# A change to a kernel

A Trainium2 kernel in raw Bass. Each change is traced through the code before it is run; then its result is given, and at the end why.

## The inputs

The reference program's inputs, by name, type and shape:

~~~text
r_dense_features: float32 [2048, 128]
ids: int32 [2048, 26]
tbl_0: float32 [125000, 128]
tbl_1: float32 [12500, 128]
tbl_2: float32 [1000, 128]
tbl_3: float32 [1250, 128]
tbl_4: float32 [1000, 128]
tbl_5: float32 [1000, 128]
tbl_6: float32 [1000, 128]
tbl_7: float32 [12500, 128]
tbl_8: float32 [1250, 128]
tbl_9: float32 [12500, 128]
tbl_10: float32 [1000, 128]
tbl_11: float32 [12500, 128]
tbl_12: float32 [1250, 128]
tbl_13: float32 [1250, 128]
tbl_14: float32 [12500, 128]
tbl_15: float32 [1250, 128]
tbl_16: float32 [1250, 128]
tbl_17: float32 [1250, 128]
tbl_18: float32 [1250, 128]
tbl_19: float32 [12500, 128]
tbl_20: float32 [12500, 128]
tbl_21: float32 [12500, 128]
tbl_22: float32 [1250, 128]
tbl_23: float32 [1000, 128]
tbl_24: float32 [1000, 128]
tbl_25: float32 [1000, 128]
W_top1: float32 [607, 512]
b_top1: float32 [512]
W_top2: float32 [512, 256]
b_top2: float32 [256]
W_top3: float32 [256, 1]
~~~

## The kernel

This version passes the check below. Lines that stand in the diff are not repeated here, as marked.

~~~python
import concourse.bass as bass
from concourse import mybir
from contextlib import ExitStack
BATCH = 2048
# ... lines 5 to 48 stand in the diff
    f32r = mybir.dt.float32r
    i32 = mybir.dt.int32
    ALU = mybir.AluOpType
    RELU = mybir.ActivationFunctionType.Relu
    ctx = ExitStack()
# ... lines 54 to 107 stand in the diff
        dense_stored = sem("dense_stored")
# ... lines 109 to 157 stand in the diff
                sp.dma_start(w1_sb[0:n, 1 + c, :], w1[2 * P + at:2 * P + at + n, :]).then_inc(weights_loaded, 16)
            sp.dma_start(w2_sb[:], w2.rearrange("(c p) n -> p c n", p=P)).then_inc(weights_loaded, 16)
# ... lines 160 to 473 stand in the diff
    from concourse.bass_utils import run_bass_kernel_spmd
    def pair_row(i, j):
        a, b = sorted((ORDER[i], ORDER[j]))
        return P + a * (F - 1) - a * (a - 1) // 2 + b - a - 1
    w1_rows = list(range(P)) + list(range(P + PAIRS, P + PAIRS + P))
    w1_rows += [pair_row(i, j) for i in range(F) for j in range(i + 1, F)]
    ids = np.asarray(inputs["ids"])
    arrays = {
        "dense": np.asarray(inputs["r_dense_features"]),
        "ids_tiles": ids.reshape(BATCH // P, P, NUM_TABLES),
        "ids_rows": ids.T[list(LOOKED_UP)],
        "w1": np.asarray(inputs["W_top1"])[w1_rows],
        "b1": np.asarray(inputs["b_top1"]).reshape(H1C, P).T,
        "w2": np.asarray(inputs["W_top2"]),
        "b2": np.asarray(inputs["b_top2"]).reshape(H2C, P).T,
        "w3": np.asarray(inputs["W_top3"]).reshape(H2C, P).T,
        "identity": np.eye(P, dtype=np.float32),
        "row_numbers": np.arange(ROWS, dtype=np.float32).reshape(KP, KT),
# ... lines 492 to 504 stand in the diff
~~~

## The check

Each version is built for the chip and then run in the instruction-level simulator with its race detector on. The run must end, and the outputs must be finite and agree with the reference within bounds. A version can fail by a data race, a semaphore race, a deadlock, NaN or inf, wrong values, a read of memory that it has not written, or a refusal by the build. The simulator fills memory that was never written with NaN and refuses most reads of bytes that still belong to an earlier tile. The race detector takes semaphore waits and drains, with what follows from them, as order. Queue order serves between TensorE's matmuls and transposes, except in the row-tile case below; on another engine it does not order a compute instruction's write after an earlier compute instruction's read, whatever the distance. It also counts as data races, when nothing orders them, two engines on one PSUM bank and 32-partition quadrant, reads included; two matmuls from different row tiles of one tiling mode into one bank and quadrant; and two Pool instructions in which different Q7 cores both read or both write the same 16 partitions, the cores being counted from each operand's start partition. A wait on an engine's compute instruction covers its earlier compute instructions. Most reads of SBUF or PSUM bytes last written under another tensor's name are refused, padding included.

## Change 1, to the kernel above

~~~diff
--- before.py
+++ after.py
@@ -5,44 +5,39 @@
 P = 128
 NUM_TABLES = 26
 F = NUM_TABLES + 1
-PAIRS = F * (F - 1) // 2
-LOOKED_UP = (2, 4, 5, 6, 10, 23)
+FM = F - 1
+PAIRS = F * FM // 2
+LOOKED_UP = (2, 4, 5, 6, 10, 23, 24)
 GATHERED = tuple(f for f in range(NUM_TABLES) if f not in LOOKED_UP)
 ORDER = (0,) + tuple(1 + f for f in GATHERED + LOOKED_UP)
 X = len(LOOKED_UP)
-NG = len(GATHERED)
-NT = 1 + NG
+NT = 1 + len(GATHERED)
 ROWS = 1000
 KT = 8
 KP = ROWS // KT
+B = 32
 TILES = 4
 GROUPS = BATCH // (P * TILES)
+ALL_TILES = GROUPS * TILES
 GS = P * TILES
-XC = X // 2
+QUADS = P // 4
 PAIR_SAMPLES = 2 * P
+CHUNKS = ((0, 1, 2, 3), (4, 5, 6))
+HALF = 2
 TB = 4
-NB = -(-NT // TB)
+NB = NT // TB
 QB = 4
-GB = P // (4 * QB)
-FS = 32
+GB = QUADS // QB
+ZC = [(c, min(P, PAIRS - c)) for c in range(0, PAIRS, P)]
+PAIR_AT = [sum(FM - k for k in range(i)) for i in range(F)]
 H1, H2 = 512, 256
 H1C, H2C = H1 // P, H2 // P
-ZC = [(c, min(P, PAIRS - c)) for c in range(0, PAIRS, P)]
-CB = [list(range(i, min(i + TB, F - 1))) for i in range(0, F - 1, TB)]
-USE_D = len(CB)
-USE_L1 = USE_D + len(ZC)
-USE_L2 = USE_L1 + H1C
-USE_L3 = USE_L2 + H2C
+USE_L2 = H1C
+USE_L3 = H1C + H2C
 USES = USE_L3 + 1
-PAIR_AT = [sum(F - 1 - k for k in range(i)) for i in range(F)]
-def same_bank_before(use):
-    bank = mlp_bank(use)
-    u = use - 1
-    while (mlp_bank(u) if u >= 0 else mlp_bank(u + USES)) != bank:
-        u -= 1
-    return u
-def mlp_bank(use):
-    return use % 2
+assert NT % TB == 0 and NB % 2 == 1 and sum(len(c) for c in CHUNKS) == X
+def counts(value):
+    return not isinstance(value, int) or value > 0
 def dlrm_kernel(nc, dense, ids_tiles, ids_rows, gathered_tables, looked_up_tables, w1, b1, w2, b2, w3,
                 identity_c, row_numbers_c, out):
     f32 = mybir.dt.float32
@@ -54,54 +49,56 @@
     with ctx:
         def sb(name, shape, dt=f32):
             return ctx.enter_context(nc.sbuf_tensor(name, shape, dt))
+        def bank(name):
+            return ctx.enter_context(nc.psum_tensor(name, [P, 512], f32))
         def sem(name):
             return ctx.enter_context(nc.semaphore(name))
         identity = sb("identity", [P, P])
         row_numbers = sb("row_numbers", [KP, KT])
         indices = sb("indices", [P, TILES, NUM_TABLES], i32)
-        ids_of_chunk = sb("ids_of_chunk", [P, XC * PAIR_SAMPLES], i32)
+        ids = [sb(f"ids{h}", [P, HALF, PAIR_SAMPLES], i32) for h in range(2)]
         rows = sb("rows", [P, 2, NT, P])
         table_hi = sb("table_hi", [KP, X, KT * P], f32r)
         table_lo = sb("table_lo", [KP, X, KT * P], f32r)
-        onehot = sb("onehot", [KP, KT, XC * PAIR_SAMPLES], f32r)
-        rows_t = sb("rows_t", [P, TILES, P, FS])
-        dots = sb("dots", [P, P, F])
-        dense_t = sb("dense_t", [P, 2, 4, P])
-        pairs = sb("pairs", [P, 4, H1])
+        onehot = sb("onehot", [KP, 2, KT, PAIR_SAMPLES], f32r)
+        rows_t = sb("rows_t", [P, TILES, QUADS, 4, B])
+        dots = sb("dots", [P, QUADS, FM])
+        turned = sb("turned", [P, FM, B])
+        pairs = sb("pairs", [P, PAIRS])
         pairs_t = sb("pairs_t", [P, len(ZC), GS])
+        dense_t = sb("dense_t", [P, 2, GS])
+        h1_t = sb("h1_t", [P, H1C, GS])
+        h2_t = sb("h2_t", [P, H2C, GS])
         w1_sb = sb("w1_sb", [P, 1 + len(ZC), H1])
         w2_sb = sb("w2_sb", [P, H1C, H2])
         w3_sb = sb("w3_sb", [P, H2C])
         b1_sb = sb("b1_sb", [P, H1C])
         b2_sb = sb("b2_sb", [P, H2C])
-        y_sb = sb("y_sb", [1, GS])
-        h1_t = pairs
-        h2_t = pairs_t
-        w1_dense2 = pairs_t[:, 0, :]
-        STAGED = 3
-        staged = [dots[:, :, :].rearrange("p q f -> p (q f)")[0:KP, s * KT * P:(s + 1) * KT * P]
-                  for s in range(STAGED)]
-        def bank(name):
-            return ctx.enter_context(nc.psum_tensor(name, [P, 512], f32))
+        y_sb = h2_t[0:1, 0, :]
+        w1_dense2 = pairs_t[:, 2, :]
+        staged = [h1_t[0:KP, 0:2, :].rearrange("p c n -> p (c n)"),
+                  h1_t[0:KP, 2:4, :].rearrange("p c n -> p (c n)"),
+                  pairs_t[0:KP, 0:2, :].rearrange("p c n -> p (c n)")]
+        STAGED = len(staged)
         transpose_banks = [bank(f"transpose_bank{i}") for i in range(2)]
         lookup_banks = [bank(f"lookup_bank{i}") for i in range(2)]
         dots_banks = [bank(f"dots_bank{i}") for i in range(2)]
-        mlp_banks = [bank(f"mlp_bank{i}") for i in range(2)]
+        layer_banks = [bank(f"layer_bank{i}") for i in range(2)]
         identity_loaded = sem("identity_loaded")
         numbers_loaded = sem("numbers_loaded")
         weights_loaded = sem("weights_loaded")
         table_staged = [sem(f"table_staged{s}") for s in range(STAGED)]
         hi_made = sem("hi_made")
         lo_made = sem("lo_made")
-        padding_cleared = sem("padding_cleared")
+        memory_cleared = sem("memory_cleared")
         dense_weights_summed = sem("dense_weights_summed")
         indices_loaded = [sem(f"indices_loaded{t}") for t in range(TILES)]
-        ids_loaded = sem("ids_loaded")
+        ids_loaded = [sem(f"ids_loaded{h}") for h in range(2)]
         dense_loaded = [sem(f"dense_loaded{s}") for s in range(2)]
+        gathers_begun = sem("gathers_begun")
         gathered = [[sem(f"gathered{s}_{b}") for b in range(NB)] for s in range(2)]
-        gathers_begun = sem("gathers_begun")
         onehot_made = sem("onehot_made")
-        lookup_done = sem("lookup_done")
+        looked_up = sem("looked_up")
         lookup_stored = sem("lookup_stored")
         transposed = sem("transposed")
         transposed_stored = sem("transposed_stored")
@@ -109,49 +106,75 @@
         dots_done = sem("dots_done")
         dots_stored_act = sem("dots_stored_act")
         dots_stored_dve = sem("dots_stored_dve")
-        mlp_done = sem("mlp_done")
-        mlp_stored = sem("mlp_stored")
+        dots_turned = sem("dots_turned")
+        pairs_packed = sem("pairs_packed")
+        pairs_transposed = sem("pairs_transposed")
+        pairs_t_stored = sem("pairs_t_stored")
+        layer_done = sem("layer_done")
+        layer_stored = sem("layer_stored")
         out_stored = sem("out_stored")
-        def tile_of(g, t):
-            return g * TILES + t
-        def chunk_end(tile):
-            return (tile + 1) * XC
-        def rows_t_of(tile_slot):
-            return rows_t[:, tile_slot, :, :].rearrange("p s f -> p f s")
+        def looked_up_before(g, t, k=0):
+            return (g * 2 + t // 2) * X + (len(CHUNKS[0]) if t % 2 else 0) + k
+        def lookup_slot(t, k):
+            return looked_up_before(0, t, k) % 2
+        def after(g, t):
+            return (g, t + 1) if t + 1 < TILES else (g + 1, 0)
+        FIRST_STEPS = [(0, 0), (0, 1), (0, 2)]
+        LAST = (GROUPS - 1, TILES - 1)
         block = ctx.enter_context(nc.Block())
         @block.sync
         def _(sp):
-            def load_tile(g, t, first):
-                tile = tile_of(g, t)
-                s = t % 2
-                if not first:
+            def load_indices(g, t):
+                tile = g * TILES + t
+                if counts(tile - 3):
                     sp.wait_ge(transposed, (tile - 3) * NB)
                 sp.dma_start(indices[:, t, :], ids_tiles[bass.ds(tile, 1), :, :].rearrange("a p f -> p (a f)")
                              ).then_inc(indices_loaded[t], 16)
-                if not (first and t < 2):
+            def load_dense(g, t):
+                tile = g * TILES + t
+                if counts(tile - 1):
                     sp.wait_ge(transposed, (tile - 1) * NB)
-                sp.dma_start(rows[:, s, 0, :], dense[bass.ds(tile * P, P), :]).then_inc(dense_loaded[s], 16)
-                if not (first and t == 0):
-                    sp.wait_ge(onehot_made, tile)
-                sp.dma_start(
-                    ids_of_chunk[:, :].rearrange("p (x n) -> p x n", x=XC),
-                    ids_rows[s * XC:(s + 1) * XC, bass.ds(g * GS + (t // 2) * PAIR_SAMPLES, PAIR_SAMPLES)]
-                    .partition_broadcast(P)).then_inc(ids_loaded, 16)
+                sp.dma_start(rows[:, t % 2, 0, :], dense[bass.ds(tile * P, P), :]
+                             ).then_inc(dense_loaded[t % 2], 16)
+            def load_ids(g, t, h):
+                tables = CHUNKS[t % 2][h * HALF:(h + 1) * HALF]
+                before = looked_up_before(g, t)
+                made = before if h else before - len(CHUNKS[(t + 1) % 2]) + HALF
+                if counts(made):
+                    sp.wait_ge(onehot_made, made)
+                sp.dma_start(ids[h][:, 0:len(tables), :],
+                             ids_rows[tables[0]:tables[-1] + 1,
+                                      bass.ds(g * GS + (t // 2) * PAIR_SAMPLES, PAIR_SAMPLES)]
+                             .partition_broadcast(P)).then_inc(ids_loaded[h], 16)
+            def load_tile(g, t):
+                load_indices(g, t)
+                load_ids(g, t, 0)
+                load_ids(g, t, 1)
+                load_dense(g, t)
             def stage_table(x):
+                s = x % STAGED
                 if x >= STAGED:
                     sp.wait_ge(lo_made, x - STAGED + 1)
                 full = KP // 16 * 16
                 src = looked_up_tables[x].rearrange("(p k) d -> p (k d)", k=KT)
-                sp.dma_start(staged[x % STAGED][0:full, :], src[0:full, :]).then_inc(table_staged[x % STAGED], 16)
-                sp.dma_start(staged[x % STAGED][full:KP, :], src[full:KP, :]).then_inc(table_staged[x % STAGED], 16)
-            load_tile(0, 0, True)
+                sp.dma_start(staged[s][0:full, :], src[0:full, :]).then_inc(table_staged[s], 16)
+                sp.dma_start(staged[s][full:KP, :], src[full:KP, :]).then_inc(table_staged[s], 16)
+            load_indices(0, 0)
+            stage_table(0)
+            load_ids(0, 0, 0)
             sp.dma_start(row_numbers[:], row_numbers_c).then_inc(numbers_loaded, 16)
-            for x in range(STAGED):
-                stage_table(x)
+            stage_table(1)
             sp.dma_start(identity[:], identity_c).then_inc(identity_loaded, 16)
-            for x in range(STAGED, X):
-                stage_table(x)
-            load_tile(0, 1, True)
+            load_dense(0, 0)
+            stage_table(2)
+            load_ids(0, 0, 1)
+            stage_table(3)
+            stage_table(4)
+            load_indices(0, 1)
+            stage_table(5)
+            stage_table(6)
+            load_ids(0, 1, 0)
+            load_dense(0, 1)
             sp.dma_start(w1_sb[:, 0, :], w1[0:P, :]).then_inc(weights_loaded, 16)
             sp.dma_start(w1_dense2, w1[P:2 * P, :]).then_inc(weights_loaded, 16)
             for c, (at, n) in enumerate(ZC):
@@ -160,314 +183,369 @@
             sp.dma_start(w3_sb[:], w3).then_inc(weights_loaded, 16)
             sp.dma_start(b1_sb[:], b1).then_inc(weights_loaded, 16)
             sp.dma_start(b2_sb[:], b2).then_inc(weights_loaded, 16)
-            for t in range(2, TILES):
-                load_tile(0, t, True)
+            load_indices(0, 2)
+            load_ids(0, 1, 1)
+            load_ids(0, 2, 0)
+            load_ids(0, 2, 1)
+            load_dense(0, 2)
+            load_tile(0, 3)
             with sp.Fori(1, GROUPS) as g:
                 for t in range(TILES):
-                    load_tile(g, t, False)
+                    load_tile(g, t)
         WEIGHT_LOADS = 2 + len(ZC) + 4
         @block.gpsimd
         def _(pool):
-            def gather_tile(g, t, first):
-                tile = tile_of(g, t)
-                s = t % 2
+            def gather_tile(g, t):
+                tile = g * TILES + t
                 pool.wait_ge(indices_loaded[t], (g + 1) * 16)
-                if not (first and t < 2):
+                if counts(tile - 1):
                     pool.wait_ge(transposed, (tile - 1) * NB)
                 pool.sem_inc(gathers_begun, 1)
                 for n, f in enumerate(GATHERED):
                     nc.gpsimd.indirect_dma_start(
-                        rows[:, s, 1 + n, :], None, gathered_tables[n],
-                        bass.IndirectOffsetOnAxis(indices[:, t, f:f + 1], 0)).then_inc(gathered[s][(1 + n) // TB], 16)
+                        rows[:, t % 2, 1 + n, :], None, gathered_tables[n],
+                        bass.IndirectOffsetOnAxis(indices[:, t, f:f + 1], 0)
+                    ).then_inc(gathered[t % 2][(1 + n) // TB], 16)
             for t in range(TILES):
-                gather_tile(0, t, True)
+                gather_tile(0, t)
             with pool.Fori(1, GROUPS) as g:
                 for t in range(TILES):
-                    gather_tile(g, t, False)
+                    gather_tile(g, t)
         @block.tensor
         def _(pe):
-            def look_up(g, t):
-                tile = tile_of(g, t)
-                pe.wait_ge(onehot_made, tile + 1)
-                for c in range(XC):
-                    x = (t % 2) * XC + c
-                    u = t * XC + c
-                    if not (isinstance(g, int) and g == 0 and u < 2):
-                        pe.wait_ge(lookup_stored, tile * XC + c - 1)
-                    into = lookup_banks[u % 2][:, 0:PAIR_SAMPLES]
-                    ids = onehot[:, :, c * PAIR_SAMPLES:(c + 1) * PAIR_SAMPLES]
-                    for k in range(KT):
-                        for half in (table_hi, table_lo):
-                            last = nc.tensor.matmul(into, half[:, x, k * P:(k + 1) * P], ids[:, k, :],
-                                                    start=(k == 0 and half is table_hi),
-                                                    stop=(k == KT - 1 and half is table_lo))
-                    last.then_inc(lookup_done, 1)
-            def transpose_rows(g, t):
-                tile = tile_of(g, t)
-                s = t % 2
-                pe.wait_ge(dense_loaded[s], (g * 2 + t // 2 + 1) * 16)
-                for b in range(NB):
-                    features = range(b * TB, min(NT, (b + 1) * TB))
-                    pe.wait_ge(gathered[s][b], (g * 2 + t // 2 + 1) * 16 * (len(features) - (b == 0)))
-                    u = t * NB + b
-                    if not (isinstance(g, int) and g == 0 and u < 2):
-                        pe.wait_ge(transposed_stored, tile * NB + b - 1)
-                    for i, f in enumerate(features):
-                        last = nc.tensor.transpose(transpose_banks[u % 2][:, i * P:(i + 1) * P],
-                                                   rows[:, s, f, :], identity[:])
-                    last.then_inc(transposed, 1)
-            def dot_products(g, t, first=False):
-                tile = tile_of(g, t)
+            def transpose_pairs(g, t, step):
+                tile = g * TILES + t
+                pe.wait_ge(pairs_packed, tile + 1)
+                pe.wait_ge(transposed_stored, step * NB - 1)
+                for c, (at, n) in enumerate(ZC):
+                    last = nc.tensor.transpose(transpose_banks[0][0:n, c * P:(c + 1) * P],
+                                               pairs[:, at:at + n], identity[:])
+                last.then_inc(pairs_transposed, 1)
+            def transpose_features(g, t, b):
+                tile = g * TILES + t
+                features = range(b * TB, (b + 1) * TB)
+                if b == 0:
+                    pe.wait_ge(dense_loaded[t % 2], (g * 2 + t // 2 + 1) * 16)
+                    if counts(tile):
+                        pe.wait_ge(transposed_stored, tile * NB)
+                elif b == 1:
+                    if counts(tile - 1):
+                        pe.wait_ge(pairs_t_stored, tile - 1)
+                else:
+                    pe.wait_ge(transposed_stored, tile * NB + b - 1)
+                pe.wait_ge(gathered[t % 2][b], (g * 2 + t // 2 + 1) * 16 * (TB - (b == 0)))
+                into = transpose_banks[(b + 1) % 2]
+                for i, f in enumerate(features):
+                    last = nc.tensor.transpose(into[:, i * P:(i + 1) * P], rows[:, t % 2, f, :], identity[:])
+                last.then_inc(transposed, 1)
+            def look_up(g, t, k):
+                x = CHUNKS[t % 2][k]
+                before = looked_up_before(g, t, k)
+                pe.wait_ge(onehot_made, before + 1)
+                if counts(before - 1):
+                    pe.wait_ge(lookup_stored, before - 1)
+                s = lookup_slot(t, k)
+                for n in range(KT):
+                    for half in (table_hi, table_lo):
+                        last = nc.tensor.matmul(lookup_banks[s][:, 0:PAIR_SAMPLES],
+                                                half[:, x, n * P:(n + 1) * P], onehot[:, s, n, :],
+                                                start=(n == 0 and half is table_hi),
+                                                stop=(n == KT - 1 and half is table_lo))
+                last.then_inc(looked_up, 1)
+            def dot_products(g, t):
+                tile = g * TILES + t
                 pe.wait_ge(transposed_stored, (tile + 1) * NB)
-                pe.wait_ge(lookup_stored, (tile - t % 2 + 2) * XC)
-                quads = rows_t[:, t, :, :].rearrange("p (q j) f -> p q j f", j=4)
+                pe.wait_ge(lookup_stored, (g * 2 + t // 2 + 1) * X)
                 for i in range(GB):
-                    if not (first and i < 2):
+                    if counts(tile * GB + i - 1):
                         pe.wait_ge(dots_stored_act, tile * GB + i - 1)
                         pe.wait_ge(dots_stored_dve, tile * GB + i - 1)
                     for b in range(QB):
-                        quad = quads[:, i * QB + b, :, :]
-                        last = nc.tensor.matmul(dots_banks[i % 2][:, b * 4 * F:(b + 1) * 4 * F],
-                                                quad.rearrange("p j f -> p (j f)"), quad[:, :, 0:F],
-                                                start=True, stop=True)
+                        quad = rows_t[:, t, i * QB + b, :, :]
+                        last = nc.tensor.matmul(dots_banks[i % 2][0:3 * B + FM, b * 4 * FM:(b + 1) * 4 * FM],
+                                                quad.rearrange("p j f -> p (j f)")[:, 1:1 + 3 * B + FM],
+                                                quad[:, :, 0:FM], start=True, stop=True)
                     last.then_inc(dots_done, 1)
-            def claim(g, use):
-                before = same_bank_before(use)
-                if before >= 0:
-                    pe.wait_ge(mlp_stored, g * USES + before + 1)
-                return mlp_banks[mlp_bank(use)]
-            def stage_c(g):
-                pe.wait_ge(dots_stored_act, (g + 1) * TILES * GB)
-                pe.wait_ge(dots_stored_dve, (g + 1) * TILES * GB)
-                for n, features in enumerate(CB):
-                    into = claim(g, n)
-                    for k, i in enumerate(features):
-                        last = nc.tensor.transpose(into[:, k * P:(k + 1) * P], dots[:, :, i], identity[:])
-                    last.then_inc(mlp_done, 1)
-            def stage_d(g):
-                pe.wait_ge(mlp_stored, g * USES + USE_D)
-                for c, (at, n) in enumerate(ZC):
-                    into = claim(g, USE_D + c)
-                    for j in range(4):
-                        last = nc.tensor.transpose(into[0:n, j * P:(j + 1) * P], pairs[:, j, at:at + n],
-                                                   identity[:])
-                    last.then_inc(mlp_done, 1)
-            def layer_1(g):
-                pe.wait_ge(mlp_stored, g * USES + USE_L1)
-                pe.wait_ge(dense_stored, (g + 1) * TILES)
-                for m in range(H1C):
-                    into = claim(g, USE_L1 + m)
-                    nc.tensor.matmul(into[:], w1_sb[:, 0, m * P:(m + 1) * P],
-                                     dense_t[:, bass.ds(g % 2, 1), :, :].rearrange("p g j q -> p (g j q)"),
+            def step(g, t, look_ups=True):
+                ahead = range(len(CHUNKS[(t + 1) % 2])) if look_ups else ()
+                transpose_features(g, t, 0)
+                transpose_features(g, t, 1)
+                for k in ahead:
+                    look_up(*after(g, t), k)
+                    for b in {0: (2, 3), 1: (4,)}.get(k, ()):
+                        transpose_features(g, t, b)
+            def layer_1(g, outputs, at=0, n=GS, banks_used=0):
+                for m in outputs:
+                    use = g * USES + banks_used + m
+                    if m >= 2 or banks_used:
+                        pe.wait_ge(layer_stored, use - 1)
+                    into = layer_banks[(banks_used + m) % 2][:, 0:n]
+                    nc.tensor.matmul(into, w1_sb[:, 0, m * P:(m + 1) * P],
+                                     dense_t[:, bass.ds(g % 2, 1), at:at + n].rearrange("p g s -> p (g s)"),
                                      start=True, stop=False)
-                    for c, (_, n) in enumerate(ZC):
-                        last = nc.tensor.matmul(into[:], w1_sb[0:n, 1 + c, m * P:(m + 1) * P],
-                                                pairs_t[0:n, c, :], start=False, stop=(c == len(ZC) - 1))
-                    last.then_inc(mlp_done, 1)
-            def layer_2(g):
-                pe.wait_ge(mlp_stored, g * USES + USE_L2)
+                    for c, (_, k) in enumerate(ZC):
+                        last = nc.tensor.matmul(into, w1_sb[0:k, 1 + c, m * P:(m + 1) * P],
+                                                pairs_t[0:k, c, at:at + n], start=False,
+                                                stop=(c == len(ZC) - 1))
+                    last.then_inc(layer_done, 1)
+            def layer_2(g, at=0, n=GS, banks_used=0):
+                pe.wait_ge(layer_stored, g * USES + banks_used + USE_L2)
                 for m in range(H2C):
-                    into = claim(g, USE_L2 + m)
+                    into = layer_banks[(banks_used + USE_L2 + m) % 2][:, 0:n]
                     for c in range(H1C):
-                        last = nc.tensor.matmul(into[:], w2_sb[:, c, m * P:(m + 1) * P], h1_t[:, c, :],
+                        last = nc.tensor.matmul(into, w2_sb[:, c, m * P:(m + 1) * P], h1_t[:, c, at:at + n],
                                                 start=(c == 0), stop=(c == H1C - 1))
-                    last.then_inc(mlp_done, 1)
-            def layer_3(g):
-                pe.wait_ge(mlp_stored, g * USES + USE_L3)
-                into = claim(g, USE_L3)
+                    last.then_inc(layer_done, 1)
+            def layer_3(g, at=0, n=GS, banks_used=0):
+                pe.wait_ge(layer_stored, g * USES + banks_used + USE_L3)
+                into = layer_banks[(banks_used + USE_L3) % 2]
                 for c in range(H2C):
-                    last = nc.tensor.matmul(into[0:1, :], w3_sb[:, c:c + 1], h2_t[:, c, :],
+                    last = nc.tensor.matmul(into[0:1, 0:n], w3_sb[:, c:c + 1], h2_t[:, c, at:at + n],
                                             start=(c == 0), stop=(c == H2C - 1))
-                last.then_inc(mlp_done, 1)
+                last.then_inc(layer_done, 1)
+            for k in range(len(CHUNKS[0])):
+                pe.wait_ge(lo_made, k + 1)
+                look_up(0, 0, k)
+                if k == 0:
+                    pe.wait_ge(identity_loaded, 16)
             pe.wait_ge(lo_made, X)
-            pe.wait_ge(hi_made, X)
-            pe.wait_ge(identity_loaded, 16)
-            pe.wait_ge(padding_cleared, 1)
+            step(0, 0)
+            pe.wait_ge(memory_cleared, 2)
+            dot_products(0, 0)
+            step(0, 1)
+            transpose_pairs(0, 0, 2)
+            dot_products(0, 1)
+            step(0, 2)
+            pe.wait_ge(weights_loaded, WEIGHT_LOADS * 16)
             pe.wait_ge(dense_weights_summed, 1)
-            pe.wait_ge(weights_loaded, WEIGHT_LOADS * 16)
-            for t in range(TILES):
-                look_up(0, t)
-                transpose_rows(0, t)
-                if t > 0:
-                    dot_products(0, t - 1, first=(t == 1))
-            with pe.Fori(1, GROUPS) as g:
-                look_up(g, 0)
-                transpose_rows(g, 0)
-                dot_products(g - 1, 3)
-                look_up(g, 1)
-                stage_c(g - 1)
-                transpose_rows(g, 1)
-                dot_products(g, 0)
-                stage_d(g - 1)
-                look_up(g, 2)
-                layer_1(g - 1)
-                transpose_rows(g, 2)
-                dot_products(g, 1)
-                layer_2(g - 1)
-                look_up(g, 3)
-                layer_3(g - 1)
-                transpose_rows(g, 3)
+            with pe.Fori(0, GROUPS - 1) as g:
+                T = g * TILES
+                transpose_pairs(g, 1, T + 3)
                 dot_products(g, 2)
-                pe.wait_ge(mlp_stored, g * USES)
-            dot_products(GROUPS - 1, 3)
-            stage_c(GROUPS - 1)
-            stage_d(GROUPS - 1)
-            layer_1(GROUPS - 1)
-            layer_2(GROUPS - 1)
-            layer_3(GROUPS - 1)
+                step(g, 3)
+                transpose_pairs(g, 2, T + 4)
+                dot_products(g, 3)
+                step(g + 1, 0)
+                transpose_pairs(g, 3, T + 5)
+                dot_products(g + 1, 0)
+                pe.wait_ge(pairs_t_stored, T + 4)
+                pe.wait_ge(dense_stored, T + 4)
+                layer_1(g, (0, 1))
+                step(g + 1, 1)
+                layer_1(g, (2, 3))
+                transpose_pairs(g + 1, 0, T + 6)
+                dot_products(g + 1, 1)
+                layer_2(g)
+                step(g + 1, 2)
+                layer_3(g)
+                pe.wait_ge(layer_stored, (g + 1) * USES)
+            g, t = LAST
+            transpose_pairs(g, 1, ALL_TILES - 1)
+            dot_products(g, 2)
+            step(g, t, look_ups=False)
+            dot_products(g, t)
+            transpose_pairs(g, 2, ALL_TILES)
+            pe.wait_ge(pairs_t_stored, ALL_TILES - 1)
+            pe.wait_ge(dense_stored, ALL_TILES)
+            LAST_SAMPLES = (0, GS)
+            transpose_banks.reverse()
+            transpose_pairs(g, 3, ALL_TILES)
+            transpose_banks.reverse()
+            pe.wait_ge(pairs_t_stored, ALL_TILES)
+            layer_1(g, range(H1C))
+            layer_2(g)
+            layer_3(g)
         ACT_BLOCKS = (0, 1, 2)
         DVE_BLOCKS = (3,)
         def dots_block(i, j):
-            return dots_banks[i % 2][32 * j:32 * j + 32, 0:QB * 4 * F].rearrange(
-                "p (b j f) -> p b j f", j=4, f=F)[:, :, j, :]
+            return dots_banks[i % 2][B * j:B * j + FM, 0:QB * 4 * FM].rearrange(
+                "p (b j f) -> p b j f", j=4, f=FM)[:, :, j, :]
         @block.scalar
         def _(act):
-            def store_look_ups(g, t):
-                tile = tile_of(g, t)
-                for c in range(XC):
-                    u = t * XC + c
-                    f = NT + (t % 2) * XC + c
-                    act.wait_ge(lookup_done, tile * XC + c + 1)
-                    pair = rows_t[:, t - t % 2:t - t % 2 + 2, :, :]
-                    nc.scalar.copy(pair[:, :, :, f],
-                                   lookup_banks[u % 2][:, 0:PAIR_SAMPLES].rearrange("p (a s) -> p a s", a=2)
-                                   ).then_inc(lookup_stored, 1)
-            def store_transposed(g, t):
-                tile = tile_of(g, t)
-                for b in range(NB):
-                    n = min(NT, (b + 1) * TB) - b * TB
-                    into = transpose_banks[(t * NB + b) % 2]
-                    act.wait_ge(transposed, tile * NB + b + 1)
-                    if b == 0:
-                        nc.scalar.copy(
-                            dense_t[:, bass.ds(g % 2, 1), :, t * 32:(t + 1) * 32].rearrange("p g j q -> p q (g j)"),
-                            into[:, 0:P].rearrange("p (q j) -> p q j", j=4)).then_inc(dense_stored, 1)
-                    nc.scalar.copy(rows_t_of(t)[:, b * TB:b * TB + n, :],
-                                   into[:, 0:n * P].rearrange("p (f s) -> p f s", f=n)
-                                   ).then_inc(transposed_stored, 1)
+            def store_look_up(g, t, k):
+                s = lookup_slot(t, k)
+                act.wait_ge(looked_up, looked_up_before(g, t, k) + 1)
+                pair = rows_t[:, t - t % 2:t - t % 2 + 2, :, :, NT + CHUNKS[t % 2][k]]
+                nc.scalar.copy(pair.rearrange("p a q j -> p a j q"),
+                               lookup_banks[s][:, 0:PAIR_SAMPLES].rearrange("p (a j q) -> p a j q", a=2, j=4)
+                               ).then_inc(lookup_stored, 1)
+            def store_features(g, t, b):
+                into = transpose_banks[(b + 1) % 2]
+                act.wait_ge(transposed, (g * TILES + t) * NB + b + 1)
+                if b == 0:
+                    nc.scalar.copy(dense_t[:, bass.ds(g % 2, 1), t * P:(t + 1) * P].rearrange("p g s -> p (g s)"),
+                                   into[:, 0:P]).then_inc(dense_stored, 1)
+                nc.scalar.copy(rows_t[:, t, :, :, b * TB:(b + 1) * TB].rearrange("p q j f -> p f j q"),
+                               into[:, :].rearrange("p (f j q) -> p f j q", f=TB, j=4)
+                               ).then_inc(transposed_stored, 1)
+            def step(g, t, look_ups=True):
+                ahead = range(len(CHUNKS[(t + 1) % 2])) if look_ups else ()
+                store_features(g, t, 0)
+                store_features(g, t, 1)
+                for k in ahead:
+                    store_look_up(*after(g, t), k)
+                    for b in {0: (2, 3), 1: (4,)}.get(k, ()):
+                        store_features(g, t, b)
             def store_dots(g, t):
-                tile = tile_of(g, t)
+                tile = g * TILES + t
+                if counts(tile):
+                    act.wait_ge(dots_turned, tile)
                 for i in range(GB):
                     act.wait_ge(dots_done, tile * GB + i + 1)
-                    q = t * 32 + i * QB
                     for j in ACT_BLOCKS:
-                        last = nc.scalar.copy(dots[32 * j:32 * j + 32, q:q + QB, :], dots_block(i, j))
+                        last = nc.scalar.copy(dots[B * j:B * j + FM, i * QB:(i + 1) * QB, :], dots_block(i, j))
                     last.then_inc(dots_stored_act, 1)
-            def store_layer_1(g):
-                for m in range(H1C):
-                    act.wait_ge(mlp_done, g * USES + USE_L1 + m + 1)
-                    nc.scalar.activation(h1_t[:, m, :], mlp_banks[mlp_bank(USE_L1 + m)][:], RELU,
-                                         bias=b1_sb[:, m:m + 1]).then_inc(mlp_stored, 1)
-            def store_layer_2(g):
+            def store_layer_1(g, outputs, at=0, n=GS, banks_used=0):
+                for m in outputs:
+                    act.wait_ge(layer_done, g * USES + banks_used + m + 1)
+                    nc.scalar.activation(h1_t[:, m, at:at + n], layer_banks[(banks_used + m) % 2][:, 0:n], RELU,
+                                         bias=b1_sb[:, m:m + 1]).then_inc(layer_stored, 1)
+            def store_layer_2(g, at=0, n=GS, banks_used=0):
                 for m in range(H2C):
-                    act.wait_ge(mlp_done, g * USES + USE_L2 + m + 1)
-                    nc.scalar.activation(h2_t[:, m, :], mlp_banks[mlp_bank(USE_L2 + m)][:], RELU,
-                                         bias=b2_sb[:, m:m + 1]).then_inc(mlp_stored, 1)
-            def store_layer_3(g):
-                act.wait_ge(mlp_done, g * USES + USES)
-                nc.scalar.copy(y_sb[0:1, :].rearrange("p (q j) -> p j q", j=4),
-                               mlp_banks[mlp_bank(USE_L3)][0:1, :].rearrange("p (j q) -> p j q", j=4)
-                               ).then_inc(mlp_stored, 1)
-                act.wait_ge(mlp_stored, g * USES + USES)
-                act.dma_start(out[0:1, bass.ds(g * GS, GS)], y_sb[:]).then_inc(out_stored, 16)
+                    act.wait_ge(layer_done, g * USES + banks_used + USE_L2 + m + 1)
+                    nc.scalar.activation(h2_t[:, m, at:at + n],
+                                         layer_banks[(banks_used + USE_L2 + m) % 2][:, 0:n], RELU,
+                                         bias=b2_sb[:, m:m + 1]).then_inc(layer_stored, 1)
+            def store_layer_3(g, at=0, n=GS, banks_used=0):
+                act.wait_ge(layer_done, g * USES + banks_used + USES)
+                nc.scalar.copy(y_sb[:, at:at + n], layer_banks[(banks_used + USE_L3) % 2][0:1, 0:n]
+                               ).then_inc(layer_stored, 1)
+                act.wait_ge(layer_stored, g * USES + banks_used + USES)
+                act.dma_start(out[0:1, bass.ds(g * GS + at, n)], y_sb[:, at:at + n]).then_inc(out_stored, 16)
             for x in range(X):
                 act.wait_ge(table_staged[x % STAGED], (x // STAGED + 1) * 32)
                 nc.scalar.copy(table_hi[:, x, :], staged[x % STAGED]).then_inc(hi_made, 1)
+            for k in range(len(CHUNKS[0])):
+                store_look_up(0, 0, k)
+            step(0, 0)
+            act.wait_ge(memory_cleared, 2)
+            store_dots(0, 0)
+            step(0, 1)
+            store_dots(0, 1)
+            step(0, 2)
             act.wait_ge(weights_loaded, WEIGHT_LOADS * 16)
-            for t in range(TILES):
-                store_look_ups(0, t)
-                store_transposed(0, t)
-                if t > 0:
-                    store_dots(0, t - 1)
-            with act.Fori(1, GROUPS) as g:
-                store_look_ups(g, 0)
-                store_transposed(g, 0)
-                store_dots(g - 1, 3)
-                store_look_ups(g, 1)
-                store_transposed(g, 1)
-                store_dots(g, 0)
-                store_look_ups(g, 2)
-                store_layer_1(g - 1)
-                store_transposed(g, 2)
-                store_dots(g, 1)
-                store_layer_2(g - 1)
-                store_look_ups(g, 3)
-                store_layer_3(g - 1)
-                store_transposed(g, 3)
+            with act.Fori(0, GROUPS - 1) as g:
                 store_dots(g, 2)
-                act.wait_ge(out_stored, g * 16)
-            store_dots(GROUPS - 1, 3)
-            store_layer_1(GROUPS - 1)
-            store_layer_2(GROUPS - 1)
-            store_layer_3(GROUPS - 1)
+                step(g, 3)
+                store_dots(g, 3)
+                step(g + 1, 0)
+                store_dots(g + 1, 0)
+                store_layer_1(g, (0, 1))
+                step(g + 1, 1)
+                store_layer_1(g, (2, 3))
+                store_dots(g + 1, 1)
+                store_layer_2(g)
+                step(g + 1, 2)
+                store_layer_3(g)
+                act.wait_ge(out_stored, (g + 1) * 16)
+            g, t = LAST
+            store_dots(g, 2)
+            step(g, t, look_ups=False)
+            store_dots(g, t)
+            store_layer_1(g, range(H1C))
+            store_layer_2(g)
+            store_layer_3(g)
             act.wait_ge(out_stored, GROUPS * 16)
         @block.vector
         def _(dve):
-            def start_onehot(g, t, first=False):
-                tile = tile_of(g, t)
-                dve.wait_ge(ids_loaded, (tile + 1) * 16)
-                if not first:
-                    dve.wait_ge(lookup_done, tile * XC)
-            def make_onehot(k):
-                return nc.vector.tensor_scalar(onehot[:, k, :], ids_of_chunk[0:KP, :],
-                                               row_numbers[:, k:k + 1], None, ALU.is_equal)
+            def start_onehot(g, t, k):
+                h = k // HALF
+                before = looked_up_before(g, t, k)
+                dve.wait_ge(ids_loaded[h], (g * TILES + t + 1) * 16)
+                if counts(before - 1):
+                    dve.wait_ge(looked_up, before - 1)
+            def make_onehot(t, k, n):
+                return nc.vector.tensor_scalar(onehot[:, lookup_slot(t, k), n, :],
+                                               ids[k // HALF][0:KP, k % HALF, :],
+                                               row_numbers[:, n:n + 1], None, ALU.is_equal)
+            def whole_onehot(g, t, k):
+                start_onehot(g, t, k)
+                for n in range(KT):
+                    last = make_onehot(t, k, n)
+                last.then_inc(onehot_made, 1)
             def store_dots(g, t, i):
-                tile = tile_of(g, t)
+                tile = g * TILES + t
                 dve.wait_ge(dots_done, tile * GB + i + 1)
-                q = t * 32 + i * QB
                 for j in DVE_BLOCKS:
-                    last = nc.vector.tensor_copy(dots[32 * j:32 * j + 32, q:q + QB, :], dots_block(i, j))
+                    last = nc.vector.tensor_copy(dots[B * j:B * j + FM, i * QB:(i + 1) * QB, :], dots_block(i, j))
                 last.then_inc(dots_stored_dve, 1)
-            def step(g, t, dots_of, first=False):
-                start_onehot(g, t, first)
-                AHEAD = 2
-                for k in range(AHEAD):
-                    make_onehot(k)
+            def pack_pairs(g, t):
+                tile = g * TILES + t
+                dve.wait_ge(dots_stored_act, (tile + 1) * GB)
+                dve.wait_ge(dots_stored_dve, (tile + 1) * GB)
+                nc.vector.transpose(turned[:, :, :], dots[:, :, :].rearrange("p q i -> p i q")
+                                    ).then_inc(dots_turned, 1)
+                dve.wait_ge(dots_turned, tile + 1)
+                if counts(tile):
+                    dve.wait_ge(pairs_transposed, tile)
+                for i in range(FM):
+                    last = nc.vector.tensor_copy(pairs[:, PAIR_AT[i]:PAIR_AT[i + 1]], turned[:, i, i:FM])
+                last.then_inc(pairs_packed, 1)
+            def store_pairs_t(g, t, banks=transpose_banks):
+                tile = g * TILES + t
+                dve.wait_ge(pairs_transposed, tile + 1)
+                for c in range(0, len(ZC), 2):
+                    n = ZC[c][1]
+                    cs = min(2, len(ZC) - c)
+                    last = nc.vector.tensor_copy(
+                        pairs_t[0:n, c:c + cs, t * P:(t + 1) * P],
+                        banks[0][0:n, c * P:(c + cs) * P].rearrange("p (c s) -> p c s", c=cs))
+                last.then_inc(pairs_t_stored, 1)
+            def step(g, t, dots_of, look_ups=True):
+                ahead = after(g, t)
+                if look_ups:
+                    start_onehot(*ahead, 0)
                 for i in range(GB):
-                    if dots_of is not None:
-                        store_dots(*dots_of, i)
-                    if i + AHEAD < KT:
-                        last = make_onehot(i + AHEAD)
-                last.then_inc(onehot_made, 1)
-            def store_stage_c(g):
-                for n, features in enumerate(CB):
-                    dve.wait_ge(mlp_done, g * USES + n + 1)
-                    into = mlp_banks[mlp_bank(n)]
-                    for k, i in enumerate(features):
-                        after = into[:, k * P:(k + 1) * P].rearrange("p (j f) -> p j f", j=4)[:, :, i + 1:F]
-                        last = nc.vector.tensor_copy(pairs[:, :, PAIR_AT[i]:PAIR_AT[i + 1]], after)
-                    last.then_inc(mlp_stored, 1)
-            def store_stage_d(g):
-                for c, (_, n) in enumerate(ZC):
-                    dve.wait_ge(mlp_done, g * USES + USE_D + c + 1)
-                    nc.vector.tensor_copy(pairs_t[0:n, c, :], mlp_banks[mlp_bank(USE_D + c)][0:n, :]
-                                          ).then_inc(mlp_stored, 1)
-            nc.vector.memset(rows_t[:, :, :, F:FS], 0.0).then_inc(padding_cleared, 1)
-            for x in range(X):
+                    store_dots(*dots_of, i)
+                    if look_ups:
+                        if i == GB // 2:
+                            start_onehot(*ahead, 1)
+                        for n in range(2):
+                            j = (2 * i + n) % KT
+                            last = make_onehot(ahead[1], (2 * i + n) // KT, j)
+                            if j == KT - 1:
+                                last.then_inc(onehot_made, 1)
+                pack_pairs(*dots_of)
+                if look_ups:
+                    for k in range(2, len(CHUNKS[(t + 1) % 2])):
+                        whole_onehot(*ahead, k)
+            nc.vector.memset(dots[:], 0.0).then_inc(memory_cleared, 1)
+            nc.vector.memset(rows_t[:, :, :, :, F:B], 0.0).then_inc(memory_cleared, 1)
+            dve.wait_ge(numbers_loaded, 16)
+            def make_lo(x):
                 dve.wait_ge(table_staged[x % STAGED], (x // STAGED + 1) * 32)
                 dve.wait_ge(hi_made, x + 1)
                 nc.vector.tensor_tensor(table_lo[:, x, :], staged[x % STAGED], table_hi[:, x, :].bitcast(f32),
                                         ALU.subtract).then_inc(lo_made, 1)
-            dve.wait_ge(numbers_loaded, 16)
-            step(0, 0, None, first=True)
+            for x in range(X):
+                make_lo(x)
+                if x < len(CHUNKS[0]):
+                    whole_onehot(0, 0, x)
+            for k in range(len(CHUNKS[1])):
+                whole_onehot(0, 1, k)
             dve.wait_ge(weights_loaded, WEIGHT_LOADS * 16)
             nc.vector.tensor_tensor(w1_sb[:, 0, :], w1_sb[:, 0, :], w1_dense2, ALU.add
                                     ).then_inc(dense_weights_summed, 1)
-            step(0, 1, None)
-            step(0, 2, (0, 0))
-            step(0, 3, (0, 1))
-            with dve.Fori(1, GROUPS) as g:
-                step(g, 0, (g - 1, 2))
-                step(g, 1, (g - 1, 3))
-                store_stage_c(g - 1)
-                step(g, 2, (g, 0))
-                store_stage_d(g - 1)
-                step(g, 3, (g, 1))
-            for t in (2, 3):
-                for i in range(GB):
-                    store_dots(GROUPS - 1, t, i)
-            store_stage_c(GROUPS - 1)
-            store_stage_d(GROUPS - 1)
+            step(0, 1, (0, 0))
+            store_pairs_t(0, 0)
+            step(0, 2, (0, 1))
+            with dve.Fori(0, GROUPS - 1) as g:
+                store_pairs_t(g, 1)
+                step(g, 3, (g, 2))
+                store_pairs_t(g, 2)
+                step(g + 1, 0, (g, 3))
+                store_pairs_t(g, 3)
+                step(g + 1, 1, (g + 1, 0))
+                store_pairs_t(g + 1, 0)
+                step(g + 1, 2, (g + 1, 1))
+            g, t = LAST
+            store_pairs_t(g, 1)
+            step(g, t, (g, 2), look_ups=False)
+            for i in range(GB):
+                store_dots(g, t, i)
+            store_pairs_t(g, 2)
+            pack_pairs(g, t)
+            store_pairs_t(g, t, banks=transpose_banks[::-1])
 def kernel(**inputs):
     import numpy as np
     import concourse.bacc as bacc
@@ -492,13 +570,13 @@
     }
     for f in range(NUM_TABLES):
         arrays[f"tbl_{f}"] = np.asarray(inputs[f"tbl_{f}"])
-    arrays = {k: np.ascontiguousarray(a) for k, a in arrays.items()}
+    arrays = {f"in_{k}": np.ascontiguousarray(a) for k, a in arrays.items()}
     nc = bacc.Bacc("TRN2", target_bir_lowering=False, num_devices=1)
-    ap = {k: nc.dram_tensor(f"in_{k}", a.shape, mybir.dt.from_np(a.dtype), kind="ExternalInput").ap()
+    ap = {k[3:]: nc.dram_tensor(k, a.shape, mybir.dt.from_np(a.dtype), kind="ExternalInput").ap()
           for k, a in arrays.items()}
     out = nc.dram_tensor("out", [1, BATCH], mybir.dt.float32, kind="ExternalOutput").ap()
     dlrm_kernel(nc, ap["dense"], ap["ids_tiles"], ap["ids_rows"], [ap[f"tbl_{f}"] for f in GATHERED],
                 [ap[f"tbl_{f}"] for f in LOOKED_UP], ap["w1"], ap["b1"], ap["w2"], ap["b2"], ap["w3"],
                 ap["identity"], ap["row_numbers"], out)
-    result = run_bass_kernel_spmd(nc, [{f"in_{k}": a for k, a in arrays.items()}], core_ids=[0])
+    result = run_bass_kernel_spmd(nc, [arrays], core_ids=[0])
     return result.results[0]["out"].reshape(BATCH, 1)
~~~

### Trace

1. The diff, hunk by hunk.
- Constants: 7 looked-up tables, so 19 gathered, NT=20, NB=5, TB=4, FM=26, PAIRS=351, GB=8, QB=4. CHUNKS are (0..3) and (4..6). USES=7.
- Allocations: `ids` in two halves, `onehot` in two slots, `rows_t` as [P,4,32,4,32], `dots`, `turned`, `pairs`. `y_sb` lies in `h2_t`. `staged` lies in `h1_t` and `pairs_t`, and `w1_dense2` in `pairs_t[:,2]`.
- Semaphores: `memory_cleared`, `dots_turned`, `pairs_packed`, `pairs_transposed`, `pairs_t_stored`, `looked_up`, `layer_done`, `layer_stored`.
- Sync: new load order and waits. Pool: waits through `counts`.
- Tensor: `step` interleaves transposes with look-ups of the next tile, plus `transpose_pairs`, split layer 1 and a separate tail.
- Scalar: the mirror of that order. Vector: a 32x32 transpose through `turned`, packing, and one-hots ahead.
- Host: the `in_` prefix moves into the array names.

2. Space, in bytes per partition: identity, row numbers and indices 960; ids 4096; rows 20480; tables 57344; onehot 16384; rows_t 65536; dots and turned 6656; pairs 1404; pairs_t 6144; dense_t 4096; h1_t 8192; h2_t 4096; w1 8192; w2 4096; small ones 32. The sum is 207708. The Trainium skill's SBUF page gives about 208 KiB usable, 212992, so it fits even with a little padding. PSUM has eight one-bank tensors, exactly eight banks.

3. Does the start-up staging lock? `stage_table(3)` waits `lo_made` 1 and `stage_table(6)` waits 4. Scalar makes all seven hi parts before its first `store_look_up`. Vector reaches `make_lo(3)` after `whole_onehot(0,0,2)`, which waits `looked_up` 1. Tensor's first look-up needs only `lo_made` 1 and `onehot_made` 1. The one-hot for k=3 waits `looked_up` 2, and look-up 1 needs no store. `lo_made` 4 therefore arrives, table 6 loads and scalar proceeds. No lock here.

4. Can `ids` be overwritten too early? For t=1, h=0, `made` = 4-4+2 = 2, the two users of half 0. For t=2, h=0, `made` = 7-3+2 = 6, which covers users 4 and 5. For h=1, `made` equals `before`. These counts close the hazard. One-hot slot `before % 2` was last used by look-up `before-2`, and `looked_up >= before-1` covers it. `lookup_stored >= before-1` does the same for the PSUM bank.

5. Dot products: stationary columns 1..122 of a quad give M=122. Row 32j+i' is feature i'+1 of sample j, and columns are features 0..25. Four blocks of 104 columns make 416, within 512. Scalar reads quadrants 0..2 and vector quadrant 3, so they do not meet in one bank quadrant. Before block i, tensor waits both store semaphores for the count `tile * GB + i - 1`, which covers the block two back.

6. Does the vector transpose give the sample order? The vector-engine page of the Trainium skill says 32x32 blocks are transposed independently. `turned[32j+q, i, i']` = `dots[32j+i', q, i]`, and sample 32j+q matches the `(j q)` layout of both `store_features` and `store_look_up`. `turned[:, i, i:FM]` holds 26-i values, and PAIR_AT runs 0, 26, 51 to 351. Rows 26..31 of each quadrant are zeros from the memset, so nothing unwritten is read.

7. Vector rewriting `turned` after its own earlier reads: the next `pack_pairs` waits `dots_stored_dve`, incremented by a later vector instruction, which covers those reads. `pairs` waits `pairs_transposed >= tile`. The `w1_dense2` read precedes `pairs_packed` 1, tensor waits that, and vector waits the resulting `pairs_transposed` 1 before writing `pairs_t`. Ordered.

8. Transpose banks: b=0,2,4 use bank 1 and b=1,3 use bank 0. `transpose_pairs` takes bank 0 after `step*NB - 1`, meaning b=3 is stored. Then b=1 waits `pairs_t_stored >= tile - 1`. For tile 4g+3 that is 4g+2, reached because `transpose_pairs(g, 1, ...)` precedes it. These waits agree.

9. A middle trip, g=1: `step(1, 3)` has `ahead = range(4)`. It does b=0, b=1, look-up k=0, b=2, b=3, look-up k=1, b=4, then k=2 and k=3. `transposed` gains 5 and scalar stores in the same order. For odd ahead tiles `range(3)` still has k=0 and k=1, so again five. Layer uses 0..6 alternate banks 0,1,0,1,0,1,0, and the closing `layer_stored >= (g+1)*USES` protects the next group's bank 0. `out_stored` is waited before `h2_t` is rewritten. No fault in the loop.

10. The tail: g,t = LAST = (3,3), tile 15. After three loop trips, tiles 0..14 have been transposed, so `transposed` and `transposed_stored` both reach 75. Tensor calls `step(g, t, look_ups=False)`. Is every feature batch of tile 15 still transposed? In `step`, `ahead = range(...) if look_ups else ()`, so `ahead` is empty. Calls for b=0 and b=1 stand outside the loop. The line `for b in {0: (2, 3), 1: (4,)}.get(k, ())` stands inside `for k in ahead:`, so b=2, b=3 and b=4 are never emitted. `transposed` ends at 77.

11. Does scalar supply the missing counts? Its `step(g, t, look_ups=False)` has the same nesting: `store_features` runs for b=0 and b=1 only, and `transposed_stored` ends at 75+2 = 77. No other line increments that semaphore.

12. Tensor's next call is `dot_products(g, t)` with tile 15, whose first line is `pe.wait_ge(transposed_stored, (tile + 1) * NB)`, that is 80. With 77 the maximum it never passes. Scalar stalls in `store_dots(3,3)` at `dots_done >= 121`, as does vector's tail. No unordered access is needed to reach this point: the preceding `dot_products(3, 2)` needs 75, which is available.

13. The other tail details come later: the reversed bank for `transpose_pairs(g, 3, ALL_TILES)` would be protected by the same wait for 80, and vector passes `transpose_banks[::-1]` to match. Neither is reached.

14. Weighing: the traced races, bank conflicts, space and layout all close. The shortfall of three transpose batches is certain on every schedule, leaving a wait for 80 against a final 77. The forecast is that the kernel cannot finish and is reported as a deadlock.

Verdict before the run: it deadlocks (chance of passing: 2 in 100).

### Result

The version deadlocked.

~~~text
DeadlockException: Deadlock detected!
simulate(): machine quiescent with 27 timeline(s) still parked — deadlock:
  core 0 I-2145: parked on SemWait { wait: SyncWait { sync_type: semaphore, id: 133, ant_name: Some("transposed_stored"), wait_mode: sem_ge_imm, wait_value: Some(80), wait_reg: None }, receive_overhead_ns: 12 }
  core 0 I-2870: parked on SemWait { wait: SyncWait { sync_type: semaphore, id: 135, ant_name: Some("dots_done"), wait_mode: sem_ge_imm, wait_value: Some(121), wait_reg: None }, receive_overhead_ns: 8 }
  core 0 I-3714: parked on SemWait { wait: SyncWait { sync_type: semaphore, id: 135, ant_name: Some("dots_done"), wait_mode: sem_ge_imm, wait_value: Some(121), wait_reg: None }, receive_overhead_ns: 7 }
[cut]
~~~

## Trying a fix

Steps 10 to 12 found it: `transposed_stored` parks at 80 against 77, and both `dots_done` waits at 121, in the cut message. With look-ups off, both `step` functions must still issue batches 2 to 4, in matching order; lowering a wait would leave features missing.

~~~diff
--- before.py
+++ after.py
@@ -275,4 +275,7 @@
                     for b in {0: (2, 3), 1: (4,)}.get(k, ()):
                         transpose_features(g, t, b)
+                if not look_ups:
+                    for b in range(2, NB):
+                        transpose_features(g, t, b)
             def layer_1(g, outputs, at=0, n=GS, banks_used=0):
                 for m in outputs:
@@ -387,4 +390,7 @@
                     for b in {0: (2, 3), 1: (4,)}.get(k, ()):
                         store_features(g, t, b)
+                if not look_ups:
+                    for b in range(2, NB):
+                        store_features(g, t, b)
             def store_dots(g, t):
                 tile = g * TILES + t
~~~

Batches 2, 3 and 4 wait for `transposed_stored` 76, 77 and 78, which the stores of batches 0, 1 and 2 supply, so the total reaches 80. The newly reached tail is the risk. Its last pair transposes use bank 1 after batch 4 is stored, `pairs_packed` and `pairs_t_stored` reach 16, and layer uses start from 21. These counts close; a hidden race or value fault in code never run remains possible. No memory is added. Chance of passing: 88 in 100.

The patched version passed the check.

The run confirms that the added batches end the deadlock and that the tail then passes; the patched version was not run on a chip. The patch cures the fault: it supplies the missing transposes and stores and loosens no wait. It adds no waits beyond those inside the existing helpers. The same calls could stand in both tails after `step(g, t, look_ups=False)`.

## Why change 1 failed

The rule comes from the code: the program must emit at least as many increments as a wait demands. Before the change, `transpose_rows` and `store_transposed` ran `for b in range(NB)` outside any look-up loop. A chip would hang too, since no instruction in the program can raise the semaphore further; the Trainium skill's page on debugging hangs lists an unsatisfiable semaphore wait as a usual cause. Not run on a chip.

The trace in hindsight. The forecast was right, by the true cause. Steps 10 to 12 decided it, and they hold.

The patched version settles the space, the races and the reversed tail bank of step 13 for the checker, since the patch leaves them untouched. No step rested on omitted lines.

To carry over. When a flag empties a loop's range to drop one kind of work, list everything else nested in that loop, and compare the last trip's increments with the final wait.
